# A change to a kernel

A Trainium2 kernel in raw Bass. Each change is traced through the code before it is run; then its result is given, and at the end why.

## The inputs

From the reference program:

~~~python
kernel_name = 'mk_seq_postln_d2_jaxref_r8_7caa44'
~~~

The reference program's inputs, by name, type and shape:

~~~text
L0_attn_x: float32 [4, 512, 128]
L0_attn_W_qkv: float32 [128, 384]
L0_attn_b_qkv: float32 [384]
L0_attn_W_out: float32 [128, 128]
L0_attn_b_out: float32 [128]
L0_ffn_w_gate: float32 [16, 128]
L0_ffn_w1_e: float32 [16, 64, 128]
L0_ffn_w3_e: float32 [16, 64, 128]
L0_ffn_w2_e: float32 [16, 128, 64]
L0_ffn_w1_s: float32 [128, 128]
L0_ffn_w3_s: float32 [128, 128]
L0_ffn_w2_s: float32 [128, 128]
L1_attn_Wq: float32 [128, 128]
L1_attn_bq: float32 [128]
L1_attn_Wk: float32 [128, 128]
L1_attn_bk: float32 [128]
L1_attn_Wv: float32 [128, 128]
L1_attn_bv: float32 [128]
L1_attn_Wo: float32 [128, 128]
L1_attn_bo: float32 [128]
L1_attn_random_matrix: float32 [8, 32]
L1_ffn_W: float32 [128, 128]
L1_ffn_b: float32 [128]
L1_ffn_R: float32 [8, 128]
L1_ffn_A: float32 [8, 16, 128]
L1_ffn_B: float32 [8, 128, 16]
~~~

## The kernel

This version passes the check below. Parts that the changes do not touch are left out, as marked.

~~~python
from contextlib import ExitStack
import numpy as np
import concourse.bass as bass
from concourse import mybir
P = 128
F32 = mybir.dt.float32
BF16 = mybir.dt.bfloat16
ALU = mybir.AluOpType
ACT = mybir.ActivationFunctionType
X = mybir.AxisListType.X
NB, T, D = 4, 512, 128
NT = T // P
H, DH = 16, 8
HG = 4
NG = H // HG
GROUPS = NB * NG
KROW = 125
SROW = 72
AHEAD = 2 * HG * NT + 4
START = HG * NT + 10
E0, F0, EP = 16, 64, 8
E1, R1 = 8, 16
M1 = 32
HW = HG * DH
KVW = 2 * DH + 1
OW = HW + HG
LN_EPS = 1e-5
CW = 3
EARLY_BASE = 2
MAX_LATER = 2
TAIL = [("root", 1, 3), ("chunk", 3, 0), ("flush", 3, 0), ("root", 3, 1), ("scale", 3, 1), ("O", 2, 0), ("scale", 1, 3),
        ("O", 2, 1), ("one", 3, 0), ("x2T", 3, 0), ("AT", 2, 0), ("flush", 2, 0), ("kp", 3, 0), ("Y1", 2, 0),
        ("flush", 3, 1), ("K", 3, 0), ("qp", 3, 0), ("root", 2, 2), ("V", 3, 0), ("K", 3, 2), ("one", 3, 1), ("Q", 3, 0),
        ("Q", 3, 2), ("KV", 3, 0), ("scale", 2, 2), ("KT", 3, 0), ("O", 3, 0), ("flush", 2, 1), ("O", 3, 1), ("x3T", 2, 0),
        ("AT", 3, 0), ("lg", 2, 0), ("Y1", 3, 0), ("root", 3, 2), ("flush", 3, 2), ("advance", 2, 3), ("scale", 3, 2),
        ("la", 2, 0), ("base", 2, 0), ("x3T", 3, 0), ("ghT", 2, 0), ("lg", 3, 0), ("advance", 3, 33), ("base", 3, 0),
        ("flush", 3, 3), ("la", 3, 0), ("Y2", 2, 0), ("ghT", 3, 0), ("Y2", 3, 0), ("root", 2, 3), ("scale", 2, 3),
        ("root", 3, 3), ("scale", 3, 3), ("flush", 2, 2)]
SLOTS = (("load", 1, "any", 0, 0), ("heads", -1, "any", 0, 1), ("heads", -1, "any", 1, 3), ("load", 1, "any", 1, 5),
         ("heads", -1, "any", 2, 5), ("rope", 2, "any", 0, 7), ("split", 2, "any", 0, 7), ("load", 1, "any", 2, 8),
# ... lines 41 to 47 left out
LAST_SLOTS = ((0, "gate", 0), (16, "combine", 0), (17, "gate", 1), (29, "combine", 1))
FIRST = ((0, "gate", 2, 0), (1, "heads", 3, 0), (2, "heads", 3, 1), (3, "heads", 3, 2), (4, "heads", 3, 3),
         (6, "attnT", 3, 0), (6, "proj", 3, 0), (8, "norm", 3, 0), (8, "combine", 2, 0), (11, "resT", 3, 0),
         (11, "gate", 3, 0), (21, "combine", 3, 0))
TAIL_BANK = {("O", 2): 4, ("x2T", 3): 4, ("AT", 2): 5, ("kp", 3): 4, ("Y1", 2): 6, ("qp", 3): 4, ("V", 3): 5, ("KV", 3): 1,
             ("KT", 3): 5, ("O", 3): 1, ("x3T", 2): 4, ("lg", 2): 4, ("la", 2): 0, ("AT", 3): 7, ("Y1", 3): 3, ("ghT", 2): 4,
             ("x3T", 3): 3, ("base", 2): 7, ("lg", 3): 5, ("la", 3): 0, ("base", 3): 6, ("ghT", 3): 4}
STEPS = ((0, "chunk", 0), (1, "norm1", 0), (4, "x2T", 0), (4, "kp", 0), (4, "V", 0), (4, "qp", 0), (5, "K", 0), (5, "K", 1),
# ... lines 56 to 58 left out
WARM = {("x2T", 3): 2, ("x3T", 3): 13, ("ghT", 3): 2, ("O", 3): 4, ("AT", 3): 3, ("KT", 3): 1}
BEGIN = dict(w_kq0=4 * D, b_rope0=4, cos0=T, sin0=T)
EARLY = dict(w_v=D, ident=P, bv_row=D, w_kq=2 * D, b_rope=2, cos=T, sin=T)
LATE = dict(w_out=D, bout_row=D, wg=E0, reset16=NT * E0, reset8=NT * E1, w1=E0 * F0, w3=E0 * F0, w2=EP * D, w1s=D, w3s=D, w2s=D,
            wq1=D, wk1=D, wv1=D, wo1=D, rbd=H * M1, bq_col=1, bk_col=1, bv1_row=D, bo1_row=D, mask=HW,
            lr=E1, la=E1 * R1, lw=D, lb=D, lb_row=D)
def columns(widths):
    at, out = 0, {}
    for name, n in widths.items():
        out[name] = (at, at + n)
        at += n
    return out, at
BEGIN_AT, BEGIN_N = columns(BEGIN)
EARLY_AT, EARLY_N = columns(EARLY)
LATE_AT, LATE_N = columns(LATE)
LATE_FIRST = LATE_AT["reset8"][1]
LATE_PIECES = 8
def program(nc, x_in, xT_in, begin_in, early_in, late_in, identb_in, ones_in, stack_dram, w_dram, out):
    with ExitStack() as ctx:
        def sb(name, shape, dt=F32):
            return ctx.enter_context(nc.sbuf_tensor(name, shape, dt))
        def sem(name):
            return ctx.enter_context(nc.semaphore(name))
        early = sb("early", [P, EARLY_N])
        late = sb("late", [P, LATE_N])
        c_ = {k: early[:, a:b] for k, (a, b) in EARLY_AT.items()}
        c_.update({k: late[:, a:b] for k, (a, b) in LATE_AT.items()})
        begin = late[:, LATE_N - BEGIN_N:LATE_N]
        c_.update({k: begin[:, a:b] for k, (a, b) in BEGIN_AT.items()})
        ident = c_["ident"]
        identb = sb("identb", [P, P], BF16)
        xT = sb("xT", [P, NB * T])
        res = sb("res", [P, NB * NT, D])
        z = sb("z", [P, 3, NT, D])
        rot = sb("rot", [P, 4, T])
        parts = sb("parts", [P, 2, 3, T], BF16)
        QS = [sb(f"QS{i}", [P, H, T], BF16) for i in range(2)]
        KS = [sb(f"KS{i}", [P, H, T], BF16) for i in range(2)]
        VA = [sb(f"VA{i}", [P, NT, H, 32]) for i in range(2)]
        probs = sb("probs", [P, 2, HG, T])
        OU = sb("OU", [P, 2, NG, T])
        negmax = sb("negmax", [P, 4, HG * NT])
        maxrem = sb("maxrem", [P, 2, HG * NT])
        maxq = sb("maxq", [P, 2, 3, HG * NT], BF16)
        maxp = sb("maxp", [3 * HG * NT, 2, P], BF16)
        rden = sb("rden", [P, NT, H])
        attn = sb("attn", [P, 2, NT, D])
        attnT = sb("attnT", [P, T])
        stats = sb("stats", [P, NT, 6])
        mv = sb("mv", [P, NB, NT, 2])
        var = sb("var", [P, NB, NT])
        rstd = sb("rstd", [P, NB, NT])
        minus_half = sb("minus_half", [P, NT])
        plus1 = sb("plus1", [P, 1])
        rt = sb("rt", [P, 24, NT * E0])
        wT = sb("wT", [E0, T])
# ... lines 115 to 120 left out
        VK = sb("VK", [P, NT, 2 * NG, KVW])
        kvt = sb("kvt", [P, P])
        KVB = sb("KVB", [P, NG, OW])
# ... lines 124 to 132 left out
        QF = A1.rearrange("p (i c t) -> p i c t", i=2, c=NT)
        KF = B1[:, 0:4 * T].rearrange("p (n f) -> p n f", n=NT)
# ... lines 135 to 140 left out
        psum = ctx.enter_context(nc.psum_tensor("psum", [P, 8, 512], F32))
        ps = [psum[:, i, :] for i in range(8)]
        x_ld, rope_ld, table_ld, early_ld, late0_ld, late_ld, ones_ld, init_pool, init_dve, vsum_done = (
            sem(n) for n in ("x_ld", "rope_ld", "table_ld", "early_ld", "late0_ld", "late_ld", "ones_ld", "init_pool",
                             "init_dve", "vsum_done"))
        warm_set, pad_pool, pad_dve = (sem(n) for n in ("warm_set", "pad_pool", "pad_dve"))
        res_ld = [sem(f"res_ld{b}") for b in range(NB)]
        sm_full, sm_free, s_full, exp_done, pv_done, o_evac = (
            sem(n) for n in ("sm_full", "sm_free", "s_full", "exp_done", "pv_done", "o_evac"))
        ps_full = [sem(f"ps_full{i}") for i in range(8)]
        rot0_done, rot_done, v_done, maxq_done, maxp_done, identb_ld = (
            sem(n) for n in ("rot0_done", "rot_done", "v_done", "maxq_done", "maxp_done", "identb_ld"))
# ... lines 153 to 157 left out
        attn_done, attnT_done, resT_done, x2T_done, x3T_done = (
            sem(n) for n in ("attn_done", "attnT_done", "resT_done", "x2T_done", "x3T_done"))
# ... lines 160 to 167 left out
        dve_chain, pool_chain = (sem(n) for n in ("dve_chain", "pool_chain"))
# ... lines 169 to 173 left out
        MISC = 7
        HALVES = GROUPS * NT * 2
        SCORES = GROUPS * NT * HG
        PAIRS = EP + 1
        last = NB - 1
        ropes = [("rope", 0, m) for m in range(4)] + [("rope", 1, m) for m in (0, 2)]
        RAMP = AHEAD - START
        def maxima_at(w):
            return 2 + (w % 2 == 0 and w // 2 < RAMP)
        def maxima_until(w):
            return START + 2 * (w + 1) + min(w // 2 + 1, RAMP)
        slots = [[] for _ in range(HALVES)]
        for G in range(1, GROUPS):
# ... lines 187 to 257 left out
        def features_of(b):
            return 4 * b + (2 if b == last else 4)
        def two_banks(u):
            return psum[:, turn[u][0]:turn[u][0] + 2, :]
        def sm_bank(u):
            return ps[(4, 5, 0, 1, 2, 3)[u % 6] if u < HG * NT else 3 + u % 3]
        def bank_of(u):
            return ps[turn[u][0]]
        def wait_free(eng, u):
            bank, n = turn[u]
            if n:
                eng.wait_ge(*read_out(uses[bank][n - 1]))
        def wait_full(eng, u):
            bank, n = turn[u]
            eng.wait_ge(ps_full[bank], n + 1 - sum(v[0] == "y_e" for v in uses[bank][:n]))
        def fullness(u):
            return ps_full[turn[u][0]]
        block = ctx.enter_context(nc.Block())
        @block.sync
        def _(sp):
# ... lines 278 to 285 left out
            def store_part(b, i, p):
                sp.wait_ge(split_done[i], 3 * b + p + 1)
                rows_ = stack_dram[b, i].rearrange("(x y d) h t -> x y d h t", x=3, y=3)
                rows_ = rows_[p] if i == 0 else rows_[:, p]
                sp.dma_start(rows_.rearrange("c d h t -> (d h) c t"),
                             parts[:, i, p, :].unsqueeze(1).to_broadcast([P, 3, T])).then_inc(parts_st[i], 16)
            def load_stack(b, g, i):
                sp.wait_ge(parts_st[i], 48 * (b + 2))
                if b == 1 and g == 0:
                    sp.wait_ge(pad_pool, 3 if i else 2)
                if b >= 2:
                    sp.wait_ge(s_full, NG * HG * NT * (b - 2) + HG * NT * (g + 1))
                h0, h1 = HG * g, HG * (g + 1)
                if b:
                    src = stack_dram[b, i, :, h0:h1, :]
                else:
                    src = begin_stack(i)[:, HW * g:HW * (g + 1), :].rearrange("r (d k) t -> r d (k t)", k=HG)
                sp.dma_start((KS, QS)[i][b % 2][0:SROW, h0:h1, :], src).then_inc(qk_ld[b % 2][g], 16)
            def begin_stack(i):
                return stack_dram[0, i].rearrange("(r d) h t -> r (d h) t", d=DH)
            def begin_part(i, p, q0, q1):
                sp.wait_ge(split_done[i], p + 1)
                rows_ = begin_stack(i).rearrange("(x y) q t -> x y q t", x=3)
                rows_ = rows_[p] if i == 0 else rows_[:, p]
                sp.dma_start(rows_[:, q0:q1, :].rearrange("c q t -> q c t"),
                             parts[q0:q1, i, p, :].unsqueeze(1).to_broadcast([q1 - q0, 3, T])).then_inc(parts_st[i], 16)
            def begin_heads(i, h0, h1, done):
                sp.wait_ge(parts_st[i], 48)
                if h0 == 0:
                    sp.wait_ge(*((pad_dve, 1) if i else (pad_pool, 1)))
                src = begin_stack(i)[:, 0:HW, :].rearrange("r (d k) t -> r d k t", k=HG)[:, :, h0:h1, :]
                sp.dma_start((KS, QS)[i][0][0:SROW, h0:h1, :], src.rearrange("r d k t -> r d (k t)")).then_inc(done, 16)
            def load_max(G):
                sp.wait_ge(maxp_done, G + 1)
                g = G % NG
                dst = QS[(G // NG) % 2][KROW:KROW + 3, HG * g:HG * (g + 1), :]
                sp.dma_start(dst.rearrange("i h (q t) -> i (h q) t", q=NT), maxp[:, G % 2, :])\
                    .then_inc(maxrow_ld[G % 2], 16)
            def load_res(b):
                sp.dma_start(res[:, b * NT:(b + 1) * NT, :], x_in[b * T:(b + 1) * T, :].rearrange("(n p) d -> p n d", p=P))\
                    .then_inc(res_ld[b], 16)
            def load_late(j):
                if j == 0:
                    sp.dma_start(late[:, 0:LATE_FIRST], late_in[:, 0:LATE_FIRST]).then_inc(late0_ld, 16)
                    return
                if j == 1:
                    sp.wait_ge(rot0_done, 4)
                n = LATE_N - LATE_FIRST
                c0, c1 = (LATE_FIRST + n * (j - 1 + k) // LATE_PIECES for k in range(2))
                sp.dma_start(late[:, c0:c1], late_in[:, c0:c1]).then_inc(late_ld, 16)
            def store_weights(b):
                sp.wait_ge(wT_done, b + 1)
                sp.dma_start(w_dram[b], wT[:, :].unsqueeze(1).to_broadcast([E0, 8, T])).then_inc(w_st, 16)
            def load_weights(j):
                b, p = divmod(j, EP)
                if p == 0:
                    sp.wait_ge(w_st, 16 * (b + 1))
                if j >= CW:
                    b0, p0 = divmod(j - CW, EP)
                    sp.wait_ge(hid_done, b0 * PAIRS + p0 + 1)
                src = w_dram[b, 2 * p:2 * p + 2].rearrange("e r t -> (e r) t").unsqueeze(1).to_broadcast([16, 8, T])
                sp.dma_start(cw[:, j % CW, :], src).then_inc(cw_ld[j % CW], 16)
# ... lines 348 to 395 left out
        def _(pool):
            n = [0]
            def link(ins):
                n[0] += 1
                ins.then_inc(pool_chain, 1)
                pool.wait_ge(pool_chain, n[0])
            def tt(o, a, b, op):
                return nc.gpsimd.tensor_tensor(out=o, in0=a, in1=b, op=op)
            def rope_split(b, i):
                v = rot[:, 2 * i, :]
                pool.wait_ge(rot_done, 2 * (b - 1) + i + 1)
                pool.wait_ge(parts_st[i], 48 * (b + 1))
                link(tt(v, v, c_["cos"], ALU.mult))
                link(tt(rot[:, 2 * i + 1, :], rot[:, 2 * i + 1, :], c_["sin"], ALU.mult))
                link(tt(v, v, rot[:, 2 * i + 1, :], ALU.add))
                nc.gpsimd.tensor_scalar(parts[:, i, 0, :], v, 1.0, None, ALU.mult).then_inc(split_done[i], 1)
            def rest_split(b, i):
                v = rot[:, 2 * i, :]
                pool.wait_ge(split_done[i], 3 * b + 1)
                link(tt(v, v, parts[:, i, 0, :], ALU.subtract))
                nc.gpsimd.tensor_scalar(parts[:, i, 1, :], v, 1.0, None, ALU.mult).then_inc(split_done[i], 1)
                pool.wait_ge(split_done[i], 3 * b + 2)
                tt(parts[:, i, 2, :], v, parts[:, i, 1, :], ALU.subtract).then_inc(split_done[i], 1)
            def deviation(k, b):
                pool.wait_ge(stat_done[k], b + 1)
                link(nc.gpsimd.tensor_scalar(var[:, b, :], mv[:, b, :, 1], LN_EPS, None, ALU.add))
                tt(rstd[:, b, :], var[:, b, :], minus_half[:, :], ALU.pow).then_inc(rstd_done[k], 1)
            def add_row(name, k, b):
                v = res[:, b * NT:(b + 1) * NT, :]
                tt(v, v, c_[name].unsqueeze(1).to_broadcast([P, NT, D]), ALU.add).then_inc(bias_done[k], 1)
            def beside_pool(kind, a, m):
                if kind == "rope" and m % 2 == 0 and a:
# ... lines 428 to 438 left out
                if kind == "norm3":
                    deviation(3, a)
                if kind == "x2T":
                    pool.wait_ge(x2T_done, a + 1)
                    add_row("bo1_row", 2, a)
                if kind == "x3T":
                    pool.wait_ge(x3T_done, a + 1)
                    add_row("lb_row", 3, a)
            link(nc.gpsimd.memset(minus_half[:, :], -0.5))
            nc.gpsimd.memset(warm_in[:, :], 0.0).then_inc(warm_set, 1)
            pool.wait_ge(warm_set, 1)
            for i, v in enumerate((B0, B1)):
                nc.gpsimd.memset(v[P // 2:P, :], 0.0).then_inc(pad_pool, 1)
                pool.wait_ge(pad_pool, i + 1)
            for i in range(2):
                link(nc.gpsimd.memset(VA[i][:, :, :, DH + 1:], 0.0))
                nc.gpsimd.memset(VA[i][:, :, :, DH:DH + 1], 1.0).then_inc(init_pool, 1)
                pool.wait_ge(init_pool, i + 1)
            nc.gpsimd.memset(VK[:, :, :, :], 1.0).then_inc(init_pool, 1)
            pool.wait_ge(init_pool, 3)
            link(nc.gpsimd.memset(ones_b[:, :], 1.0))
            link(nc.gpsimd.memset(minus1[:, :], -1.0))
            nc.gpsimd.memset(share_b[:, :], 1.0 / P).then_inc(init_pool, 1)
            pool.wait_ge(init_pool, 4)
            nc.gpsimd.memset(A1[P // 2:P, :], 0.0).then_inc(pad_pool, 1)
            pool.wait_ge(pad_pool, 3)
            pool.wait_ge(rest_ld, 16)
            for i in range(2):
                if i:
                    pool.wait_ge(maxq_done, 1)
                beside_pool("rope", 1, 2 * i)
                beside_pool("split", 1, i)
# ... lines 471 to 481 left out
        def _(pe):
            mm = nc.tensor.matmul
            tr = nc.tensor.transpose
            def scores_for_max(u):
# ... lines 486 to 493 left out
                if G:
                    pe.wait_ge(sm_free, {16: 13, 17: 14, 18: 12}[u] if u < HG * NT + 3 else u - 2)
                mm(sm_bank(u)[:, :], QS[b % 2][0:KROW, h, qt * P:(qt + 1) * P], KS[b % 2][0:KROW, h, :],
                   start=True, stop=True).then_inc(sm_full, 1)
            def scores(v):
                n, j = divmod(v, HG)
# ... lines 500 to 503 left out
                    pe.wait_ge(ones_ld, 32)
                    pe.wait_ge(sm_free, HG * NT)
                if kt == 0 and j == 0:
                    pe.wait_ge(maxrow_ld[G % 2], 16 * (G // 2 + 1))
                if v >= 3:
                    pe.wait_ge(exp_done, v - 2)
                mm(ps[v % 3][:, :], KS[b % 2][0:KROW + 3, h, kt * P:(kt + 1) * P], QS[b % 2][0:KROW + 3, h, :],
                   start=True, stop=True).then_inc(s_full, 1)
            def values(n):
                G, kt = divmod(n, NT)
                b = G // NG
                pe.wait_ge(exp_done, HG * (n + 1))
                if n % (NG * NT) == 0:
                    pe.wait_ge(v_done, b + 1)
                    pe.wait_ge(init_pool, 2)
                if kt == 0 and G:
                    pe.wait_ge(o_evac, G)
                for j in range(HG):
                    h = HG * (G % NG) + j
                    last_ = mm(ps[6][32 * j:32 * j + 32, :], VA[b % 2][:, kt, h, :], probs[:, n % 2, j, :],
                               start=(kt == 0), stop=(kt == NT - 1), tile_position=(0, 32 * j), skip_group_check=True)
                last_.then_inc(pv_done, 1)
            def base_layer(b):
                for t in range(NT):
                    n = b * T + t * P
                    mm(bank_of(("Y2", b, 0))[:, t * P:(t + 1) * P], xT[:, n:n + P], c_["lw"], start=(t == 0), stop=False,
                       skip_group_check=True)
            def plus_one(kind, b):
                pe.wait_ge(init_pool, 4)
                for i in range(4):
                    wait_free(pe, (kind, b, i))
                    mm(bank_of((kind, b, i))[:, :], ones_b[:, :], share_b[:, :], start=True, stop=False, skip_group_check=True)
            def beside_pe(kind, b, m):
                if kind == "one":
                    plus_one("KQ"[m], b)
                    return
# ... lines 540 to 543 left out
                if (kind, b) in WARM:
                    wait_free(pe, (kind, b, m))
                    keep_warm(WARM[kind, b], bank_of((kind, b, m)))
                if kind in ("K", "Q") and m % 2:
                    return
                if kind in ("norm", "norm1", "norm2", "norm3", "chunk", "load", "split", "store", "late", "res", "maxq", "dev", "flush",
                            "advance", "root", "scale"):
                    return
                u = (kind, b, m)
                o = bank_of(u)
                def tile_of(t):
                    return xT[:, b * T + t * P:b * T + (t + 1) * P]
                def cols(t, n_=P):
                    return o[:, t * n_:(t + 1) * n_]
                if kind == "heads" and m == 0:
                    pe.wait_ge(o_evac, NG * (b + 1))
                if kind == "attnT":
                    pe.wait_ge(attn_done, NT * (b + 1))
                if kind == "AT":
                    pe.wait_ge(attn_done, NB * NT + 2 * (b + 1))
                if kind == "proj":
                    pe.wait_ge(attnT_done, b + 1)
                    if b == 0:
                        pe.wait_ge(late0_ld, 16)
                if kind == "Y1":
                    pe.wait_ge(attnT_done, NB + b + 1)
                if kind in ("resT", "x2T", "x3T"):
                    pe.wait_ge(res_done[("resT", "x2T", "x3T").index(kind)], b + 1)
                if kind == "gate":
                    pe.wait_ge(resT_done, b + 1)
                if kind == "combine":
# ... lines 575 to 600 left out
                        pe.wait_ge(rest_ld, 16)
                    w_ = c_["w_kq"][:, m // 2 * D:(m // 2 + 1) * D] if b else c_["w_kq0"][:, m * D:(m + 1) * D]
                    last_ = mm(o[:, :], w_, xT[:, b * T:(b + 1) * T], start=True, stop=True)
                if kind == "val":
                    if b == 2:
                        pe.wait_ge(x_ld, 32)
                    for t in range(NT):
                        last_ = mm(cols(t), tile_of(t), c_["w_v"], start=True, stop=True)
                if kind == "max":
                    pe.wait_ge(maxq_done, b + 1)
                    if b == 0:
                        pe.wait_ge(identb_ld, 16)
                    last_ = mm(o[0:3 * HG * NT, 0:P], maxq[:, b % 2, :, :].rearrange("p i k -> p (i k)"), identb[:, :],
                               start=True, stop=True)
                if kind == "heads":
                    for g in range(NG):
                        last_ = tr(cols(g), OU[:, b % 2, g, m * P:(m + 1) * P], ident)
                if kind in ("attnT", "AT"):
                    for t in range(NT):
                        last_ = tr(cols(t), attn[:, b % 2, t, :], ident)
                if kind in ("proj", "Y1"):
                    for t in range(NT):
                        last_ = mm(cols(t), attnT[:, t * P:(t + 1) * P], c_["w_out" if kind == "proj" else "wo1"],
                                   start=True, stop=True)
                if kind in ("resT", "x2T", "x3T"):
                    for t in range(NT):
                        last_ = tr(cols(t), res[:, b * NT + t, :], ident)
                if kind == "gate":
                    for t in range(NT):
                        last_ = mm(cols(t, E0), tile_of(t), c_["wg"], start=True, stop=True)
                if kind == "combine":
                    for t in range(NT):
# ... lines 633 to 635 left out
                if kind == "K":
# ... lines 637 to 639 left out
                    for t in range(2):
                        for r, out_ in enumerate((o, bank_of(other))):
# ... lines 642 to 645 left out
                            if t and not r:
                                last_.then_inc(fullness(u), 1)
                    u = other
                if kind == "V":
                    for t in range(NT):
                        last_ = mm(cols(t), tile_of(t), c_["wv1"], start=True, stop=True)
                if kind == "Q":
# ... lines 653 to 655 left out
                    for c, out_ in ((m, o), (m + 1, bank_of(other))):
# ... lines 657 to 659 left out
                        if c == m:
                            last_.then_inc(fullness(u), 1)
                    u = other
                if kind == "KV":
# ... lines 664 to 686 left out
                if kind == "Y2":
                    if b < EARLY_BASE:
                        base_layer(b)
                    for t in range(NT):
                        last_ = mm(cols(t), ghT[:, t * P:(t + 1) * P], c_["lb"], start=False, stop=True,
                                   skip_group_check=True)
                last_.then_inc(fullness(u), 1)
            def keep_warm(count, bank=ps[6]):
                for _ in range(count):
                    mm(bank[:, :], warm_in[:, 0:P], warm_in[:, :], start=True, stop=True)
# ... lines 697 to 718 left out
            def ahead():
                if u_next[0] < GROUPS * HG * NT:
                    scores_for_max(u_next[0])
                u_next[0] += 1
# ... lines 723 to 734 left out
            def down(i):
                b, p = divmod(i, PAIRS)
                pe.wait_ge(hid_done, i + 1)
                u = ("y_e", b, 0)
                if p == 0:
                    wait_free(pe, u)
                w2 = c_["w2s"] if p == EP else c_["w2"][:, p * D:(p + 1) * D]
                for t in range(NT):
                    last_ = mm(bank_of(u)[:, t * D:(t + 1) * D], hid[:, i % 3, t * P:(t + 1) * P], w2,
                               start=(p == 0 and t == 0), stop=(p == EP and t == NT - 1), skip_group_check=True)
                last_.then_inc(down_done, 1)
            pe.wait_ge(exp_done, SCORES)
            pe.wait_ge(sm_free, GROUPS * HG * NT)
            pe.wait_ge(late_ld, 16 * LATE_PIECES)
            for i in range(NB * PAIRS):
                b, p = divmod(i, PAIRS)
                for kind, w, ws in (("gate_e", "w1", "w1s"), ("up_e", "w3", "w3s")):
                    u = (kind, i, 0)
                    wait_free(pe, u)
                    wt = c_[ws] if p == EP else c_[w][:, p * 2 * F0:(p + 1) * 2 * F0]
                    mm(bank_of(u)[:, :], wt, xT[:, b * T:(b + 1) * T], start=True, stop=True).then_inc(fullness(u), 1)
                first = [s for s in beside[i][:1] if s[0] != "heads"]
                for s in first:
# ... lines 758 to 762 left out
            down(NB * PAIRS - 1)
            for s in layer2:
                beside_pe(*s)
        @block.scalar
        def _(act):
            fn = nc.scalar.activation
            def exps(v):
                n, j = divmod(v, HG)
                act.wait_ge(s_full, v + 1)
                if n >= 2:
                    act.wait_ge(pv_done, n - 1)
                fn(probs[:, n % 2, j, :], ps[v % 3][:, :], ACT.Exp, scale=float(DH) ** -0.5).then_inc(exp_done, 1)
            def outputs(G):
                b = G // NG
                act.wait_ge(pv_done, NT * (G + 1))
                if b >= 2 and G % NG == 0:
                    wait_full(act, ("heads", b - 2, 3))
                fn(OU[:, b % 2, G % NG, :], ps[6][:, :], ACT.Copy).then_inc(o_evac, 1)
            def beside_act(kind, a, m):
                u = (kind, a, m)
                if kind == "max":
                    wait_full(act, u)
                    if a >= 2:
                        act.wait_ge(maxrow_ld[a % 2], 16 * (a // 2))
                    fn(maxp[:, a % 2, :], bank_of(u)[0:3 * HG * NT, 0:P], ACT.Copy).then_inc(maxp_done, 1)
                if kind == "rope" and a:
                    wait_full(act, u)
                    act.wait_ge(rest_ld, 16)
                    act.wait_ge(split_done[m // 2], 3 * a)
                    fn(rot[:, m, :], bank_of(u)[:, :], ACT.Identity, bias=c_["b_rope"][:, m // 2:m // 2 + 1])
                    lo, hi = slice(0, P // 2), slice(P // 2, P)
                    fn(rot[lo, m + 1, :], bank_of(u)[hi, :], ACT.Identity, bias=c_["b_rope"][hi, m // 2:m // 2 + 1])
                    fn(rot[hi, m + 1, :], bank_of(u)[lo, :], ACT.Identity, bias=c_["b_rope"][lo, m // 2:m // 2 + 1]).then_inc(rot_done, 1)
                if kind == "KV":
                    wait_full(act, u)
                    if a:
                        wait_full(act, ("KT", a - 1, 0))
                    fn(kvt[:, :], bank_of(u)[:, 0:P], ACT.Copy).then_inc(kvt_done, 1)
                if kind in ("attnT", "AT"):
                    wait_full(act, u)
# ... lines 803 to 806 left out
                    if kind == "attnT" and a:
                        wait_full(act, ("proj", a - 1, 0))
                    fn(attnT[:, :], bank_of(u)[:, :], ACT.Copy).then_inc(attnT_done, 1)
                if kind in ("resT", "x2T", "x3T"):
                    wait_full(act, u)
# ... lines 812 to 815 left out
                if kind == "gate":
                    wait_full(act, u)
                    if a:
                        act.wait_ge(wfin_done, a)
                    fn(rt[:, 0, :], bank_of(u)[:, 0:NT * E0], ACT.Exp, scale=-1.0).then_inc(expneg_done, 1)
                if kind == "combine":
                    wait_full(act, u)
                    if a:
                        act.wait_ge(w_st, 16 * a)
                    fn(wT[:, :], bank_of(u)[0:E0, :], ACT.Copy, scale=0.5).then_inc(wT_done, 1)
                if kind == "kp":
                    wait_full(act, u)
                    if a:
                        wait_full(act, ("K", a - 1, 3))
                    fn(kT, bank_of(u)[:, :], ACT.Identity, bias=c_["bk_col"]).then_inc(kT_done, 1)
                if kind == "qp":
                    wait_full(act, u)
                    if a:
                        wait_full(act, ("Q", a - 1, 3))
                    fn(qT, bank_of(u)[:, :], ACT.Identity, bias=c_["bq_col"]).then_inc(qT_done, 1)
                if kind == "K" and a == last:
                    wait_full(act, u)
                    wait_full(act, (kind, a, m + 1))
                    if m == 0:
                        act.wait_ge(kf_done, 4 * a)
                    fn((ek_, kone)[m // 2], two_banks(u), ACT.Exp, bias=minus1[:, 0:1]).then_inc(expk_done, 1)
                elif kind == "K":
                    i = 4 * a + m
# ... lines 844 to 846 left out
                    fn(ek_[:, i % 2, :], bank_of(u)[:, :], ACT.Exp)
                    fn(kone[:, i % 2, :], bank_of(u)[:, :], ACT.Identity, bias=plus1[:, 0:1]).then_inc(expk_done, 1)
                if kind == "Q" and a == last:
                    wait_full(act, u)
                    wait_full(act, (kind, a, m + 1))
                    if m == 0:
                        act.wait_ge(qf_done, 4 * a)
                    fn((eq_, qone)[m // 2], two_banks(u), ACT.Exp, bias=minus1[:, 0:1]).then_inc(expq_done, 1)
                elif kind == "Q":
                    i = 4 * a + m
# ... lines 857 to 859 left out
                    fn(eq_[:, i % 2, :], bank_of(u)[:, :], ACT.Exp)
                    fn(qone[:, i % 2, :], bank_of(u)[:, :], ACT.Identity, bias=plus1[:, 0:1]).then_inc(expq_done, 1)
                if kind == "lg":
                    act.wait_ge(lsub_done, a + 1)
                    fn(rl[:, 1, :], rl[:, 0, :], ACT.Exp).then_inc(lexp_done, 1)
                if kind == "la":
                    wait_full(act, u)
                    if a:
                        wait_full(act, ("ghT", a - 1, 0))
                    fn(gh.rearrange("p n d -> p (n d)"), bank_of(u)[:, :], ACT.Copy).then_inc(lh_done, 1)
                if kind == "ghT":
                    wait_full(act, u)
                    if a:
                        wait_full(act, ("Y2", a - 1, 0))
                    fn(ghT[:, :], bank_of(u)[:, :], ACT.Copy).then_inc(ghT_done, 1)
            act.wait_ge(init_dve, 1)
            fn(rt[:, 23, 0:1], plus1[:, 0:1], ACT.Exp)
            for p in range(2):
                for i in range(2):
                    act.wait_ge(vsum_done, 2 * p + i + 1)
                    fn(parts[:, i, p, :], rot[:, 2 * i, :], ACT.Copy).then_inc(split_done[i], 1)
            for s in ropes[4:]:
                beside_act(*s)
            beside_act("max", 0, 0)
            for v in range(4):
                exps(v)
            for n in range(HALVES // 2):
                for j in range(HG):
                    if HG * n + 4 + j < SCORES:
                        exps(HG * n + 4 + j)
                    if j == 2 and n % NT == NT - 1:
                        outputs(n // NT)
                    if j % 2:
                        for s in slots[2 * n + j // 2]:
                            beside_act(*s)
            for i in range(NB * PAIRS):
                u = ("gate_e", i, 0)
                wait_full(act, u)
                if i >= 2:
                    act.wait_ge(hid_done, i - 1)
                fn(gate_s[:, i % 2, :], bank_of(u)[:, :], ACT.Tanh, scale=0.5).then_inc(tanh_done, 1)
                for s in beside[i]:
                    beside_act(*s)
            for s in layer2:
                beside_act(*s)
        @block.vector
        def _(dve):
            V = nc.vector
            n = [0]
            def link(ins):
                n[0] += 1
                ins.then_inc(dve_chain, 1)
                dve.wait_ge(dve_chain, n[0])
            def after(ins):
                n[0] += 1
                at = n[0]
                ins.then_inc(dve_chain, 1)
                yield
                dve.wait_ge(dve_chain, at)
            urgent, routing = [], []
            def step(count):
                for _ in range(count):
                    while urgent or routing:
                        chain = urgent or routing
                        if next(chain[0], "end") != "end":
                            break
                        chain.pop(0)
            def finish(everything=False):
                while urgent or everything and routing:
                    step(1)
            def tt(o, a, b, op):
                return V.tensor_tensor(out=o, in0=a, in1=b, op=op)
            def r3(k, e, tile=rt):
                return tile[:, k, 0:NT * e].rearrange("p (t e) -> p t e", e=e)
            def z_of(k, b):
                return z[:, 2 if k == 1 else b % 2, :, :]
            def add_residual(k, b, y):
                dve.wait_ge(*((res_done[0] if k == 1 else bias_done[k]), b + 1))
                if k == 0 and b >= 2:
                    dve.wait_ge(res_done[0], b - 1)
                if k == 1 and b:
                    dve.wait_ge(res_done[1], b)
                if k == 2:
                    dve.wait_ge(*((res_done[3], b - 1) if b >= 2 else (res_done[0], b + 3)))
                if k == 3:
                    dve.wait_ge(res_done[2], b + 1)
                tt(z_of(k, b), y.rearrange("p (t d) -> p t d", d=D), res[:, b * NT:(b + 1) * NT, :], ALU.add)\
                    .then_inc(sum_done[k], 1)
            stats_used = []
            def statistics(k, b):
# ... lines 950 to 958 left out
                for t in range(NT):
                    ins = V.bn_aggr(mv[:, b, t, :], stats[:, t, :])
                ins.then_inc(stat_done[k], 1)
                yield
            def normalise(k, b):
                dve.wait_ge(rstd_done[k], b + 1)
                target = outb if k == 3 else res
                for t in range(NT):
                    ins = V.tensor_scalar(target[:, b * NT + t, :], z_of(k, b)[:, t, :], mv[:, b, t, 0:1],
                                          rstd[:, b, t:t + 1], ALU.subtract, ALU.mult)
                    if t == NT - 1:
                        ins.then_inc(res_done[k], 1)
                    yield
            def chosen(tile, vals, k, e, at, floor):
                rest, sel = r3(at + 1, e, tile), r3(at, e, tile)
                for t in range(NT):
                    ins = V.max(top8[:, t, 8 - k:16 - k], vals[:, t, :])
                yield from after(ins)
                for t in range(NT):
                    ins = V.match_replace(out=rest[:, t, :], in_to_replace=top8[:, t, 0:8], in_values=vals[:, t, :],
                                          imm_value=floor)
                yield from after(ins)
                yield from after(tt(sel, vals, rest, ALU.is_gt))
            def route(a):
# ... lines 983 to 1012 left out
                if a:
                    wait_full(dve, ("combine", a - 1, 0))
                tt(wfin[:, :, :], w, tot.unsqueeze(2).to_broadcast([P, NT, E0]), ALU.mult).then_inc(wfin_done, 1)
                yield
            def lora_gates(b):
# ... lines 1018 to 1035 left out
                v = gh.rearrange("p n (e r) -> p n e r", r=R1)
                tt(v, v, gate8[:, :, :].unsqueeze(3).to_broadcast([P, NT, E1, R1]), ALU.mult).then_inc(gh_done, 1)
                yield
            def reduce_scores(u):
                G, i = divmod(u, HG * NT)
                dve.wait_ge(sm_full, u + 1)
                if i == 0 and G >= 4:
                    dve.wait_ge(maxq_done, G - 3)
                V.tensor_reduce(out=negmax[:, G % 4, i:i + 1], in_=sm_bank(u)[:, :], axis=X, op=ALU.max,
                                negate=True).then_inc(sm_free, 1)
            def split_max(G):
                dve.wait_ge(sm_free, HG * NT * (G + 1))
                if G >= 2:
                    wait_full(dve, ("max", G - 2, 0))
                v, r, o = negmax[:, G % 4, :], maxrem[:, G % 2, :], maxq[:, G % 2, :, :]
                yield from after(V.tensor_copy(o[:, 0, :], v))
                yield from after(tt(r, v, o[:, 0, :], ALU.subtract))
                yield from after(V.tensor_copy(o[:, 1, :], r))
                tt(o[:, 2, :], r, o[:, 1, :], ALU.subtract).then_inc(maxq_done, 1)
                yield
            def beside_dve(kind, a, m):
                u = (kind, a, m)
                if kind == "maxq":
                    urgent.insert(0, split_max(a))
                if kind == "val":
                    wait_full(dve, u)
                    if a >= 2:
                        dve.wait_ge(pv_done, NG * NT * (a - 1))
                    tt(VA[a % 2][:, :, :, 0:DH], bank_of(u)[:, :].rearrange("p (t h d) -> p t h d", t=NT, d=DH),
                       c_["bv_row"].rearrange("p (h d) -> p h d", d=DH).unsqueeze(1).to_broadcast([P, NT, H, DH]),
                       ALU.add).then_inc(v_done, 1)
                if kind == "heads":
                    wait_full(dve, u)
                    if a >= 2 and m == 0:
                        wait_full(dve, ("attnT", a - 2, 0))
                    v = bank_of(u)[:, :].rearrange("p (h c) -> p h c", c=32)
                    link(V.reciprocal(rden[:, m, :], v[:, :, DH]))
                    tt(attn[:, a % 2, m, :].rearrange("p (h d) -> p h d", d=DH), v[:, :, 0:DH],
                       rden[:, m, :].unsqueeze(2).to_broadcast([P, H, DH]), ALU.mult).then_inc(attn_done, 1)
                if kind in ("proj", "Y1", "Y2"):
                    wait_full(dve, u)
                    k = {"proj": 0, "Y1": 2, "Y2": 3}[kind]
                    add_residual(k, a, bank_of(u)[:, :])
                    urgent.append(statistics(k, a))
                if kind == "chunk":
                    dve.wait_ge(down_done, (a + 1) * PAIRS)
                    add_residual(1, a, bank_of(("y_e", a, 0))[:, :])
                    urgent.append(statistics(1, a))
                if kind in ("norm", "norm1", "norm2", "norm3", "resT", "x2T", "x3T", "combine", "ghT"):
                    finish(kind in ("combine", "ghT"))
                if kind[:4] == "norm":
                    urgent.append(normalise(int(kind[4:] or 0), a))
                if kind == "scale":
                    urgent.append(normalise(m, a))
# ... lines 1090 to 1109 left out
                if kind == "V":
# ... lines 1111 to 1113 left out
                    tt(VK[:, :, :, 0:2 * DH], bank_of(u)[:, :].rearrange("p (t c d) -> p t c d", t=NT, d=2 * DH),
                       c_["bv1_row"].rearrange("p (c d) -> p c d", d=2 * DH).unsqueeze(1).to_broadcast([P, NT, 2 * NG, 2 * DH]),
                       ALU.add).then_inc(vk_done, 1)
                    step(3)
                if kind == "Q" and a == last:
# ... lines 1119 to 1131 left out
                if kind == "KT":
# ... lines 1133 to 1138 left out
                    tt(KVB[:, :, 0:HW].rearrange("p c (r k) -> p c r k", r=2),
                       kv[:, :, 0:2 * DH].unsqueeze(2).to_broadcast([P, NG, 2, 2 * DH]),
                       c_["mask"].rearrange("p (r k) -> p r k", r=2).unsqueeze(1).to_broadcast([P, NG, 2, 2 * DH]),
                       ALU.mult).then_inc(kvb_done, 1)
                    step(8)
                if kind == "O":
# ... lines 1145 to 1151 left out
                    tt(attn[:, a % 2, 2 * m:2 * m + 2, :].rearrange("p t (c h d) -> p (t c) h d", h=HG, d=DH),
                       v[:, :, 0:HW].rearrange("p g (h d) -> p g h d", d=DH),
                       inv.unsqueeze(3).to_broadcast([P, 2 * NG, HG, DH]), ALU.mult).then_inc(attn_done, 1)
                    step(4)
                if kind == "lg":
# ... lines 1157 to 1159 left out
                    link(V.tensor_reduce(out=mx, in_=lg, axis=X, op=ALU.max))
                    tt(r3(0, E1, rl), lg, mx.unsqueeze(2).to_broadcast([P, NT, E1]), ALU.subtract).then_inc(lsub_done, 1)
                    routing.append(lora_gates(a))
            V.memset(plus1[:, :], 1.0).then_inc(init_dve, 1)
# ... lines 1164 to 1166 left out
            for i in range(2):
                for m in (2 * i, 2 * i + 1):
                    wait_full(dve, ("rope", 0, m))
                    V.scalar_tensor_tensor(out=rot[:, m, :], in0=ps[m][:, :], scalar=c_["b_rope0"][:, m:m + 1],
                                           in1=c_["cos0" if m % 2 == 0 else "sin0"],
                                           op0=ALU.add, op1=ALU.mult).then_inc(rot0_done, 1)
                dve.wait_ge(rot0_done, 2 * i + 2)
                tt(rot[:, 2 * i, :], rot[:, 2 * i, :], rot[:, 2 * i + 1, :], ALU.add).then_inc(vsum_done, 1)
            for i in range(2):
                dve.wait_ge(split_done[i], 1)
# ... lines 1177 to 1198 left out
            for i in range(NB * PAIRS):
# ... lines 1200 to 1210 left out
                if p == EP:
                    V.scalar_tensor_tensor(out=hid[:, i % 3, :], in0=h_, scalar=0.5, in1=bank_of(u)[:, :],
                                           op0=ALU.mult, op1=ALU.mult).then_inc(hid_done, 1)
                else:
                    tt(prod[:, i % 2, :], h_, bank_of(u)[:, :], ALU.mult).then_inc(prod_done, 1)
                    step(2)
                    dve.wait_ge(prod_done, b * EP + p + 1)
                    j = b * EP + p
                    dve.wait_ge(cw_ld[j % CW], 16 * (j // CW + 1))
                    tt(hid[:, i % 3, :], prod[:, i % 2, :], cw[:, j % CW, :], ALU.mult).then_inc(hid_done, 1)
                step(3)
                for s in beside[i]:
# ... lines 1223 to 1225 left out
            finish()
def rows(v):
    return np.broadcast_to(np.asarray(v)[None, :], (P, v.shape[0]))
def kernel(**inputs):
# ... lines 1230 to 1250 left out
    early = dict(w_kq=np.concatenate([wk[:, order], wq[:, order]], 1), w_v=wv, b_rope=np.stack([b_k[order], b_q[order]], 1),
                 cos=cos, sin=sin,
                 ident=np.eye(P, dtype=np.float32), bv_row=rows(bq[2 * D:]))
    r = a["L1_attn_random_matrix"]
    rbd = np.zeros((D, H * M1), np.float32)
    for h in range(H):
        rbd[h * DH:(h + 1) * DH, h * M1:(h + 1) * M1] = r
    mask = np.zeros((P, HW), np.float32)
    for h in range(HG):
        mask[h * M1:(h + 1) * M1, h * DH:(h + 1) * DH] = 1.0
    def reset(e):
        v = np.ones((P, NT, e), np.float32)
        v[:, :, 0] = 0.0
        return v.reshape(P, NT * e)
    w2 = a["L0_ffn_w2_e"].transpose(0, 2, 1).reshape(EP, 2 * F0, D).transpose(1, 0, 2).reshape(P, EP * D)
    late = dict(w_out=a["L0_attn_W_out"], bout_row=rows(a["L0_attn_b_out"]), wg=a["L0_ffn_w_gate"].T,
                w1=a["L0_ffn_w1_e"].reshape(E0 * F0, D).T, w3=a["L0_ffn_w3_e"].reshape(E0 * F0, D).T, w2=w2,
                w1s=a["L0_ffn_w1_s"].T, w3s=a["L0_ffn_w3_s"].T, w2s=a["L0_ffn_w2_s"].T, reset16=reset(E0),
                wq1=a["L1_attn_Wq"], wk1=a["L1_attn_Wk"], wv1=a["L1_attn_Wv"], wo1=a["L1_attn_Wo"], rbd=rbd,
                bq_col=a["L1_attn_bq"][:, None], bk_col=a["L1_attn_bk"][:, None],
                bv1_row=rows(a["L1_attn_bv"]), bo1_row=rows(a["L1_attn_bo"]), mask=mask,
                lr=a["L1_ffn_R"].T, la=a["L1_ffn_A"].reshape(E1 * R1, D).T, lw=a["L1_ffn_W"].T,
                lb=a["L1_ffn_B"].transpose(0, 2, 1).reshape(E1 * R1, D), lb_row=rows(a["L1_ffn_b"]), reset8=reset(E1))
    bf = ml_dtypes.bfloat16
    arrays = {
        "in_x": np.ascontiguousarray(x), "in_xT": np.ascontiguousarray(x.T),
        "in_begin": np.ascontiguousarray(np.concatenate([begin[k] for k in BEGIN], 1)),
        "in_early": np.ascontiguousarray(np.concatenate([early[k] for k in EARLY], 1)),
        "in_late": np.ascontiguousarray(np.concatenate([late[k] for k in LATE], 1)),
        "in_identb": np.eye(P).astype(bf),
        "in_ones": np.ones((3, H, T), bf),
    }
    nc = bacc.Bacc("TRN2", target_bir_lowering=False, num_devices=1)
    args = [nc.dram_tensor(k, v.shape, mybir.dt.from_np(v.dtype), kind="ExternalInput").ap() for k, v in arrays.items()]
    stack_dram = nc.dram_tensor("stack_dram", (NB, 2, 9 * DH, H, T), BF16, kind="Internal").ap()
    w_dram = nc.dram_tensor("w_dram", (NB, E0, 8, T), F32, kind="Internal").ap()
    out = nc.dram_tensor("out_y", (NB * T, D), F32, kind="ExternalOutput").ap()
# ... lines 1288 to 1291 left out
~~~

## The check

Each version is built for the chip and then run in the instruction-level simulator with its race detector on. The run must end, and the outputs must be finite and agree with the reference within bounds. A version can fail by a data race, a semaphore race, a deadlock, NaN or inf, wrong values, a read of memory that it has not written, or a refusal by the build. The simulator fills memory that was never written with NaN and refuses most reads of bytes that still belong to an earlier tile.

## Change 1, to the kernel above

~~~diff
--- before.py
+++ after.py
@@ -22,6 +22,7 @@
 E1, R1 = 8, 16
 M1 = 32
 HW = HG * DH
+C9 = DH + 1
 KVW = 2 * DH + 1
 OW = HW + HG
 LN_EPS = 1e-5
@@ -96,7 +97,7 @@
         KS = [sb(f"KS{i}", [P, H, T], BF16) for i in range(2)]
         VA = [sb(f"VA{i}", [P, NT, H, 32]) for i in range(2)]
         probs = sb("probs", [P, 2, HG, T])
-        OU = sb("OU", [P, 2, NG, T])
+        OU = sb("OU", [P, 2, 2, T])
         negmax = sb("negmax", [P, 4, HG * NT])
         maxrem = sb("maxrem", [P, 2, HG * NT])
         maxq = sb("maxq", [P, 2, 3, HG * NT], BF16)
@@ -451,8 +452,10 @@
                 nc.gpsimd.memset(v[P // 2:P, :], 0.0).then_inc(pad_pool, 1)
                 pool.wait_ge(pad_pool, i + 1)
             for i in range(2):
-                link(nc.gpsimd.memset(VA[i][:, :, :, DH + 1:], 0.0))
-                nc.gpsimd.memset(VA[i][:, :, :, DH:DH + 1], 1.0).then_inc(init_pool, 1)
+                link(nc.gpsimd.memset(VA[i][:, :, :, :], 0.0))
+                v = VA[i][:, :, :, :].rearrange("p t (k g j) c -> p (t k) g j c", k=2, g=2)
+                link(nc.gpsimd.memset(v[:, :, 0, :, DH:DH + 1], 1.0))
+                nc.gpsimd.memset(v[:, :, 1, :, DH + C9:DH + C9 + 1], 1.0).then_inc(init_pool, 1)
                 pool.wait_ge(init_pool, i + 1)
             nc.gpsimd.memset(VK[:, :, :, :], 1.0).then_inc(init_pool, 1)
             pool.wait_ge(init_pool, 3)
@@ -516,12 +519,13 @@
                 if n % (NG * NT) == 0:
                     pe.wait_ge(v_done, b + 1)
                     pe.wait_ge(init_pool, 2)
-                if kt == 0 and G:
-                    pe.wait_ge(o_evac, G)
+                if kt == 0 and G and G % 2 == 0:
+                    pe.wait_ge(o_evac, G // 2)
                 for j in range(HG):
                     h = HG * (G % NG) + j
                     last_ = mm(ps[6][32 * j:32 * j + 32, :], VA[b % 2][:, kt, h, :], probs[:, n % 2, j, :],
-                               start=(kt == 0), stop=(kt == NT - 1), tile_position=(0, 32 * j), skip_group_check=True)
+                               start=(kt == 0 and G % 2 == 0), stop=(kt == NT - 1 and G % 2 == 1), tile_position=(0, 32 * j),
+                               skip_group_check=True)
                 last_.then_inc(pv_done, 1)
             def base_layer(b):
                 for t in range(NT):
@@ -556,7 +560,7 @@
                 def cols(t, n_=P):
                     return o[:, t * n_:(t + 1) * n_]
                 if kind == "heads" and m == 0:
-                    pe.wait_ge(o_evac, NG * (b + 1))
+                    pe.wait_ge(o_evac, 2 * (b + 1))
                 if kind == "attnT":
                     pe.wait_ge(attn_done, NT * (b + 1))
                 if kind == "AT":
@@ -613,8 +617,8 @@
                     last_ = mm(o[0:3 * HG * NT, 0:P], maxq[:, b % 2, :, :].rearrange("p i k -> p (i k)"), identb[:, :],
                                start=True, stop=True)
                 if kind == "heads":
-                    for g in range(NG):
-                        last_ = tr(cols(g), OU[:, b % 2, g, m * P:(m + 1) * P], ident)
+                    for k in range(2):
+                        last_ = tr(cols(k), OU[:, b % 2, k, m * P:(m + 1) * P], ident)
                 if kind in ("attnT", "AT"):
                     for t in range(NT):
                         last_ = tr(cols(t), attn[:, b % 2, t, :], ident)
@@ -775,9 +779,9 @@
             def outputs(G):
                 b = G // NG
                 act.wait_ge(pv_done, NT * (G + 1))
-                if b >= 2 and G % NG == 0:
+                if b >= 2 and G % NG == 1:
                     wait_full(act, ("heads", b - 2, 3))
-                fn(OU[:, b % 2, G % NG, :], ps[6][:, :], ACT.Copy).then_inc(o_evac, 1)
+                fn(OU[:, b % 2, G % NG // 2, :], ps[6][:, :], ACT.Copy).then_inc(o_evac, 1)
             def beside_act(kind, a, m):
                 u = (kind, a, m)
                 if kind == "max":
@@ -887,7 +891,7 @@
                 for j in range(HG):
                     if HG * n + 4 + j < SCORES:
                         exps(HG * n + 4 + j)
-                    if j == 2 and n % NT == NT - 1:
+                    if j == 2 and n % (2 * NT) == 2 * NT - 1:
                         outputs(n // NT)
                     if j % 2:
                         for s in slots[2 * n + j // 2]:
@@ -1059,19 +1063,24 @@
                     urgent.insert(0, split_max(a))
                 if kind == "val":
                     wait_full(dve, u)
-                    if a >= 2:
-                        dve.wait_ge(pv_done, NG * NT * (a - 1))
-                    tt(VA[a % 2][:, :, :, 0:DH], bank_of(u)[:, :].rearrange("p (t h d) -> p t h d", t=NT, d=DH),
-                       c_["bv_row"].rearrange("p (h d) -> p h d", d=DH).unsqueeze(1).to_broadcast([P, NT, H, DH]),
-                       ALU.add).then_inc(v_done, 1)
+                    dve.wait_ge(*((pv_done, NG * NT * (a - 1)) if a >= 2 else (init_pool, a + 1)))
+                    for g in range(NG):
+                        h, c = slice(HG * g, HG * (g + 1)), C9 * (g % 2)
+                        ins = tt(VA[a % 2][:, :, h, c:c + DH],
+                                 bank_of(u)[:, :].rearrange("p (t h d) -> p t h d", t=NT, d=DH)[:, :, h, :],
+                                 c_["bv_row"].rearrange("p (h d) -> p h d", d=DH)[:, h, :].unsqueeze(1).to_broadcast([P, NT, HG, DH]),
+                                 ALU.add)
+                    ins.then_inc(v_done, 1)
                 if kind == "heads":
                     wait_full(dve, u)
                     if a >= 2 and m == 0:
                         wait_full(dve, ("attnT", a - 2, 0))
-                    v = bank_of(u)[:, :].rearrange("p (h c) -> p h c", c=32)
-                    link(V.reciprocal(rden[:, m, :], v[:, :, DH]))
-                    tt(attn[:, a % 2, m, :].rearrange("p (h d) -> p h d", d=DH), v[:, :, 0:DH],
-                       rden[:, m, :].unsqueeze(2).to_broadcast([P, H, DH]), ALU.mult).then_inc(attn_done, 1)
+                    v = bank_of(u)[:, 0:2 * P].rearrange("p (q c) -> p q c", c=32)[:, :, 0:2 * C9]
+                    v = v.rearrange("p q (i c) -> p q i c", c=C9)
+                    d = rden[:, m, :].rearrange("p (q i) -> p q i", i=2)
+                    link(V.reciprocal(d, v[:, :, :, DH]))
+                    tt(attn[:, a % 2, m, :].rearrange("p (q i d) -> p q i d", i=2, d=DH), v[:, :, :, 0:DH],
+                       d.unsqueeze(3).to_broadcast([P, 2 * HG, 2, DH]), ALU.mult).then_inc(attn_done, 1)
                 if kind in ("proj", "Y1", "Y2"):
                     wait_full(dve, u)
                     k = {"proj": 0, "Y1": 2, "Y2": 3}[kind]
@@ -1263,7 +1272,8 @@
         v[:, :, 0] = 0.0
         return v.reshape(P, NT * e)
     w2 = a["L0_ffn_w2_e"].transpose(0, 2, 1).reshape(EP, 2 * F0, D).transpose(1, 0, 2).reshape(P, EP * D)
-    late = dict(w_out=a["L0_attn_W_out"], bout_row=rows(a["L0_attn_b_out"]), wg=a["L0_ffn_w_gate"].T,
+    place = ((2 * (f // (2 * HW)) + f // DH % 2) * HG + f // (2 * DH) % HG) * DH + f % DH
+    late = dict(w_out=a["L0_attn_W_out"][place], bout_row=rows(a["L0_attn_b_out"]), wg=a["L0_ffn_w_gate"].T,
                 w1=a["L0_ffn_w1_e"].reshape(E0 * F0, D).T, w3=a["L0_ffn_w3_e"].reshape(E0 * F0, D).T, w2=w2,
                 w1s=a["L0_ffn_w1_s"].T, w3s=a["L0_ffn_w3_s"].T, w2s=a["L0_ffn_w2_s"].T, reset16=reset(E0),
                 wq1=a["L1_attn_Wq"], wk1=a["L1_attn_Wk"], wv1=a["L1_attn_Wv"], wo1=a["L1_attn_Wo"], rbd=rbd,
~~~

### Trace

1. The hunks in order:
 - A constant `C9 = DH + 1 = 9` is added.
 - `OU` shrinks from `[P, 2, NG, T]` to `[P, 2, 2, T]`.
 - Pool now zeroes all of `VA[i]`, then writes ones in column 8 for even groups and column 17 for odd groups; `init_pool` still gets one increment per `i`.
 - `values` accumulates two groups into `ps[6]` and waits `o_evac` only for even `G`.
 - `heads` on PE waits `2 * (b + 1)` and makes two transposes instead of four.
 - `outputs` runs for odd `G` only, and its wait moves to `G % NG == 1`.
 - `val` on DVE becomes four adds with a new `init_pool` wait.
 - `heads` on DVE reads 256 columns as (q, i, c).
 - The host permutes rows of `w_out` by `place`.

2. Pool view. H = 16 splits as k=2, g=2, j=4, so h = 8k + 4g + j and h // 4 = 2k + g; the parity of the group is g. In `p (t k) g j c` the strides of t and k are 512 and 256, and 512 = 2·256, so the merge is a single step. The two memsets have shape [P, 8, 4, 1] at offsets 8 and 17 of 32 columns, in bounds. They are SBUF operands, which GpSimd may write. Does a ones memset race with the zero memset it overlaps? `link(nc.gpsimd.memset(VA[i][:, :, :, :], 0.0))` increments `pool_chain` and waits for it. The first ones memset is linked too, and the second is followed by `pool.wait_ge(init_pool, i + 1)`. Closed.

3. The full zeroing now overlaps the bytes that DVE writes in `val`; before, only columns 8 and up were set. For a=0 DVE waits (`init_pool`, 1), reached after all three memsets of `VA[0]`; for a=1 it waits 2, after `VA[1]`. For a=2 it waits `pv_done` 16, which says every matmul of batch 0 on `VA[0]` is complete; for a=3 it waits 32. No Pool instruction printed before these memsets waits on DVE: only `warm_set`, `pad_pool`, `pool_chain` and Pool's own counts are awaited. No cycle forms there, and `init_pool` rises from one engine only, each increment waited for.

4. The four adds. g=0: heads 0–3, columns 0:8; g=1: heads 4–7, columns 9:17; g=2: heads 8–11, columns 0:8; g=3: heads 12–15, columns 9:17. The ones at 8 and 17 survive every batch, and the opposite half stays zero. Each operand is [P, 4, 4, 8]; one tensor input is PSUM and the other SBUF, so only one PSUM input. Only the last add carries `v_done`. Does it cover the first three? The Trainium skill's TensorE page states the VectorE queue is strict FIFO, and its VectorE page says the next operation does not start until the pipe empties, apart from instructions that are not held; these four start in the same quadrant and write disjoint bytes, the last one started last in an in-order pipe. The increment therefore follows the earlier writes. PE's `pe.wait_ge(v_done, b + 1)` covers the matmul reads.

5. Accumulation in bank 6. G=0, kt=0: `start` is true on each of four column tiles, partitions 32j to 32j+31, each its own quadrant. The Trainium skill's PSUM page says such a matmul clears bits over the bank only for the quadrants it writes, so the four j do not disturb each other. G=0, kt=1..3: add. G=1, kt=0: `start` false, bits set, adds; kt=3 has `stop`. Rows 32j+0..8 hold group 0's sums and denominator, since group 1's columns 0..8 are zero and the exponentials are finite; rows 32j+9..17 hold group 1's; rows 18..31 are zero and written. G=2 restarts after `o_evac` 1. G=14 waits 7, G=15 has no wait and ends the pair.

6. Can another writer enter bank 6 between G=0 and G=1? `keep_warm(count, bank=ps[6])` defaults to that bank with `start=True`, and its default callers lie in the left-out lines, so where it runs is not shown. The printed WARM calls pass `bank_of(...)`. Scores use banks 0–2, the maxima `sm_bank` 3–5 after the opening. Nothing printed writes bank 6 inside a pair.

7. Evacuation. ACT calls `outputs(n // NT)` at n=7 (G=1), n=15 (G=3), …, n=63 (G=15): eight increments. `outputs(1)` waits `pv_done` 8, reached when values(7) is complete. Is there a wait cycle? At n=7, j=2 ACT first issues exps(34), belonging to n=8, which waits `pv_done` 7 only; then outputs(1) waits 8, and values(7) needs `exp_done` 32, already issued. PE's values(8) needs `o_evac` 1, after it. No cycle in these lines.

8. `heads` waits: b=0 needs `o_evac` 2 (G=1 and G=3), b=3 needs 8, exactly the total. `OU` slots `G % NG // 2`: G=1 → 0, G=3 → 1. Reuse: b=2's first write to `OU[:, 0]` is G=9, and 9 % 4 = 1 triggers the wait on ("heads", 0, 3); G=11 follows on the same engine. G=13 likewise waits for batch 1. Had the condition stayed at 0, no call would meet it; it was moved. A wait on `o_evac` elsewhere, in `read_out`, is unseen.

9. DVE `heads`. The transposes fill columns 0:256, and `bank_of(u)[:, 0:2 * P]` reads only those, so no stale column is touched. q = 4k + j, then `[:, :, 0:18]` splits as i=2, c=9. Denominator at c=8: column 8 for i=0, 17 for i=1, matching step 2. `rden[:, m, :]` is 16 = 8·2. Shapes in the multiply are [P, 8, 2, 8] everywhere, and `link` orders the reciprocal before it.

10. Feature order. attn feature f = 16q + 8i + d, head = (2k + i)·4 + j. `place` with 2·HW = 64: f=8 gives (0+1)·4+0 = 4, row 32; k=0, i=1, j=0 is head 4, agreeing. f=16 gives head 1; f=64 gives head 8; f=127 gives (2+1)·4+3 = 15, row 127. `proj` uses `attnT` columns against rows of `w_out`, so permuting rows restores the sum. Layer 2 writes `attn` through `O` and uses `wo1`, untouched. The name `f` is set in left-out lines of `kernel`; its value is not shown.

11. Could layer 2 reuse `OU` under another name at the old size? No printed line does; the aliases are partly left out. Space only shrinks.

12. Weighing: no fault follows from the printed lines. The riskiest new access is the DVE write of V into bytes that Pool now zeroes, closed by `else (init_pool, a + 1)`; next is the pairing in bank 6, closed by `start=(kt == 0 and G % 2 == 0)` with the `o_evac` wait. Left open are `f`, hidden users of `o_evac` and default `keep_warm` calls. The forecast is a pass.

Verdict before the run: it passes the check (chance of passing: 85 in 100).

### Result

The version passed the check.

## Why change 1 passed

A near version failed with a data race:

~~~text
RaceCondition: Single-core race (core 0)
WRITE(VA0) without proper synchronization with prior op WRITE(VA0) which is Pool instruction #9, but this WRITE is only synchronized with Pool instructions through #6.
Prior Instruction I-350 :  PL Memset wait:S[pad_pool]>=2 out=[dt.float32@VA0_set:[[2048, 128], [1, 2048]]] mode=Const constant=0  update:S[pool_chain]++1
Current Instruction I-4488 : DVE TensorTensor wait:S[ps_full7]>=1 out=[dt.float32@VA0_set:[[2048, 128], [512, 4], [32, 4], [1, 8]]] in=[dt.float32@psum_set+3584:[[4096, 128], [128, 4], [1, 32]], dt.float32@early_set+256:[[1666, 128], [0, 4], [1, 32]]] op=AluOpType.add 
~~~

From that version to this one:

~~~diff
--- before.py
+++ after.py
@@ -1064,6 +1064,5 @@
                 if kind == "val":
                     wait_full(dve, u)
-                    if a >= 2:
-                        dve.wait_ge(pv_done, NG * NT * (a - 1))
+                    dve.wait_ge(*((pv_done, NG * NT * (a - 1)) if a >= 2 else (init_pool, a + 1)))
                     for g in range(NG):
                         h, c = slice(HG * g, HG * (g + 1)), C9 * (g % 2)
~~~

The easiest place to break is the start of `VA[0]`. Before the change, Pool zeroed only `VA[i][:, :, :, DH + 1:]` and put ones in column 8, while DVE's `val` wrote columns 0 to 7. The bytes were disjoint, so `val` needed no wait for Pool in batches 0 and 1. The change makes Pool zero all of `VA[i]`, and the DVE adds write columns 0:8 and 9:17, inside that memset. A late memset could erase V.

The new line `dve.wait_ge(*((pv_done, NG * NT * (a - 1)) if a >= 2 else (init_pool, a + 1)))` orders the two. `init_pool` reaches 1 only after all three memsets of `VA[0]`, and 2 after those of `VA[1]`.

The near version kept only `if a >= 2`. Its message names Pool memset I-350 over all 2048 elements of `VA0` and DVE add I-4488, which waits only `S[ps_full7]>=1`. The out pattern `[512, 4], [32, 4], [1, 8]` with the PSUM offset 3584 (bank 7, column 0) fits the first add, g=0, likely in batch 0. DVE was synchronised with Pool through #6, while the memset is #9. The rule, that two writes to the same bytes need an order, comes from the message.

The trace in hindsight. The forecast was right. Step 3 decided it: it saw that the full zeroing now overlaps the bytes `val` writes, and closed it with the `init_pool` wait, 1 for a=0 and 2 for a=1. That is the pair in the near version's message.

Steps 6, 8 and 10 left points open because lines are not printed: default `keep_warm` calls on bank 6, other users of `o_evac`, and the value of `f`. The pass settles, for the simulator's inputs and schedule, that none of them breaks the kernel. The chip was not run.

To carry over. When an initialising memset is widened over bytes that another engine also writes, check that the other engine's first write to each buffer waits for the memset's completion, since disjoint columns may have been the only earlier protection.
